# A change to a kernel

A Trainium2 kernel in raw Bass. Each change is traced through the code before it is run; then its result is given, and at the end why.

## The inputs

From the reference program:

~~~python
kernel_name = 'mk_decoder_postln_d1_seqx_r4_99ec3c'
~~~

The reference program's inputs, by name, type and shape:

~~~text
x: float32 [4, 1024, 256]
ctx_768: float32 [4, 64, 192]
mask_BxS2_bf1: bool [4, 64]
L0_attn_norm1_w: float32 [256]
L0_attn_norm2_w: float32 [256]
L0_attn_in_proj_w: float32 [1024, 256]
L0_attn_in_proj_b: float32 [1024]
L0_attn_conv_w: float32 [512, 1, 4]
L0_attn_conv_b: float32 [512]
L0_attn_x_proj_w: float32 [96, 512]
L0_attn_dt_proj_w: float32 [512, 64]
L0_attn_dt_proj_b: float32 [512]
L0_attn_A_log: float32 [512, 16]
L0_attn_D_ssm: float32 [512]
L0_attn_out_proj_w: float32 [256, 512]
L0_attn_out_proj_b: float32 [256]
L0_attn_proj_write_w: float32 [256, 256]
L0_attn_proj_read_w: float32 [256, 256]
L0_attn_decay: float32 []
L0_xattn_Wq: float32 [256, 256]
L0_xattn_Wk: float32 [192, 256]
L0_xattn_Wv: float32 [192, 256]
L0_xattn_Wo: float32 [256, 256]
L0_ffn_Wg: float32 [256, 8]
L0_ffn_bg: float32 [8]
L0_ffn_W1: float32 [8, 256, 1024]
L0_ffn_b1: float32 [8, 1024]
L0_ffn_W2: float32 [8, 1024, 256]
L0_ffn_b2: float32 [8, 256]
L0_ffn_gamma: float32 [256]
L0_ffn_beta: float32 [256]
~~~

## The kernel

This version passes the check below. Parts that the changes do not touch are left out, as marked.

~~~python
from contextlib import ExitStack
import numpy as np
import concourse.bass as bass
from concourse import mybir
ALU = mybir.AluOpType
ACT = mybir.ActivationFunctionType
AX = mybir.AxisListType
F32 = mybir.dt.float32
I32 = mybir.dt.int32
U32 = mybir.dt.uint32
U8 = mybir.dt.uint8
P = 128
# ... lines 13 to 18 left out
RING = 4
BANK = 512
def offsets(stages):
    at, first = 0, {}
    for name, count in stages:
        first[name] = at
        at += count
    return first, at
def decoder_layer(nc, x, ctxT, ctx_mask, norm1_w, norm2_w, in_wT, in_b, conv_w, conv_b, xp_wT, dt_wT, dt_b,
                  A_log, D_ssm, out_wT, out_b, write_wT, read_wT, decay, Wq, Wk, Wv, Wo,
                  Wg, bg, W1, b1, W2, b2, gamma, beta, out):
    B, T, D = x.shape
    DI = out_wT.shape[0]
    NS = A_log.shape[2]
    R = dt_wT.shape[0]
    TAPS = conv_w.shape[2]
    CD, M = ctxT.shape[1], ctxT.shape[2]
    HEADS = 16
    HD = D // HEADS
    E = Wg.shape[1]
    HID = W1.shape[2]
    TT = T // P
    KD = D // P
    KI = DI // P
    HALF = T // 2
    JT = HALF // P
    KH = HID // P
    CH = B * T // BANK
    NT = B * T // P
    CP = CD // 2
    VW = HD + 1
# ... lines 50 to 55 left out
    MEM_S = [(i, h) for i in range(TT) for h in range(2) if (h + 1) * JT > i]
# ... lines 57 to 67 left out
    def bank_a(stage, j):
        return (OFF_A[stage] + j) % RING
# ... lines 70 to 77 stand in the diff
        def sem(name):
            return ctx.enter_context(nc.semaphore(name))
# ... lines 80 to 85 stand in the diff
        out_w_sb = sb("out_w_sb", [P, KI, D])
        xp_w_sb = sb("xp_w_sb", [P, KI, R + 2 * NS])
        dt_w_sb = sb("dt_w_sb", [R, DI])
        write_w_sb = sb("write_w_sb", [P, KD, D])
        read_w_sb = sb("read_w_sb", [P, KD, D])
# ... lines 91 to 122 left out
        def carve(n):
            at[0] += n
            assert at[0] <= WORDS, at
            return arena[:, at[0] - n:at[0]]
        xin = carve(TT * D).rearrange("p (t d) -> p t d", d=D)
        x1 = carve(TT * D).rearrange("p (t d) -> p t d", d=D)
        base = carve(TT * D).rearrange("p (t d) -> p t d", d=D)
# ... lines 130 to 163 left out
        attT = h_flat[:, KD * T:2 * KD * T].rearrange("p (k t) -> p k t", k=KD)
        prob = da_flat[:, 0:2 * 2 * BANK].rearrange("p (u n c) -> p u n c", u=2, n=2)
        probT = da_flat[:, 2 * 2 * BANK:4 * 2 * BANK].rearrange("p (u n c) -> p u n c", u=2, n=2)
        att = pre_flat[:, 0:2 * D].rearrange("p (u d) -> p u d", u=2)
        kblk = pre_flat[:, 1024:1024 + KD * 8 * M].rearrange("p (k h m) -> p k h m", k=KD, h=8)
# ... lines 169 to 194 stand in the diff
        beta_sb = sb("beta_sb", [P, D])
# ... lines 196 to 201 stand in the diff
        wv_sb = gate[0:CP, 2, 0:2 * D].rearrange("p (c d) -> p c d", c=2)
        w_loaded = sem("w_loaded")
        x_loaded = sem("x_loaded")
        act_full, act_drained = sem("act_full"), sem("act_drained")
        dve_full, dve_drained = sem("dve_full"), sem("dve_drained")
        consts_step = sem("consts_step")
        consts_ready = sem("consts_ready")
# ... lines 209 to 234 left out
        ln_done = sem("ln_done")
        blocks_ready = sem("blocks_ready")
# ... lines 237 to 256 stand in the diff
        def unit(b, m, s, half):
            return b * (2 * UNITS) + s * 2 + (m * UNITS + half)
        def score_job(t, n):
# ... lines 260 to 270 stand in the diff
            (out_w_sb[:, :, :], out_wT.rearrange("(k p) f -> p k f", p=P)),
            (xp_w_sb[:, :, :], xp_wT.rearrange("(k p) f -> p k f", p=P)),
            (dt_w_sb[:, :], dt_wT),
            (write_w_sb[:, :, :], write_wT.rearrange("(k p) f -> p k f", p=P)),
            (read_w_sb[:, :, :], read_wT.rearrange("(k p) f -> p k f", p=P)),
# ... lines 276 to 285 left out
            (out_b_sb[:, :], out_b.rearrange("(a n) -> a n", a=1).broadcast_to([P, D])),
            (lng[:, 0:1], decay.rearrange("(a n) -> a n", a=1).broadcast_to([P, 1])),
            (mask_u8[:, :, :], ctx_mask.rearrange("(a b) m -> a b m", a=1)),
            (wk_sb[:, :, :], Wk.rearrange("(c p) f -> p c f", p=CP)),
# ... lines 290 to 302 stand in the diff
            sp.dma_start(xin, x[0].rearrange("(t p) d -> p t d", p=P)).then_inc(x_loaded, 16)
            for dst, src in loads:
                sp.dma_start(dst, src).then_inc(w_loaded, 16)
# ... lines 306 to 330 stand in the diff
                sp.dma_start(out_v[:, q * TT:(q + 1) * TT, :], acc[:, q * TT:(q + 1) * TT, :]).then_inc(stored, 16)
# ... lines 332 to 350 stand in the diff
                               base=M - 1, pattern=[[0, 1]], channel_multiplier=-1).then_inc(consts_ready, 1)
            pool.affine_select(out=pairmask[:, 1:2], in_=pairmask[:, 1:2], compare_op=ALU.is_ge, fill=0.0,
                               base=-M, pattern=[[0, 1]], channel_multiplier=1).then_inc(consts_ready, 1)
            pool.wait_ge(act_setup, 5)
            pool.affine_select(out=strip[:, :], in_=strip[:, :], compare_op=ALU.is_ge, fill=0.0, base=-1,
                               pattern=[[1, T]], channel_multiplier=-1).then_inc(consts_ready, 1)
            pool.sem_inc(g_ready, JT + 1)
            with pool.Fori(0, B) as b:
                for m in range(2):
# ... lines 360 to 375 left out
                    with pool.Fori(0, NS) as s:
                        for half in range(2):
# ... lines 378 to 381 left out
                            for j in range(JT):
                                pool.tensor_scalar(g[:, half, j, :], uT[:, half * JT + j, :], bcol[:, half, j:j + 1],
                                                   1.0, ALU.mult, ALU.mult).then_inc(g_ready, 1)
                pool.wait_ge(dve_drained, job_d(b, "mo1", TT // 2) + RING)
                pool.wait_ge(sum01, b + 1)
                pool.tensor_tensor(base[:, :, :], base[:, :, :], o2[:, :, :], ALU.add).then_inc(base_ready, 1)
# ... lines 388 to 393 stand in the diff
            act.wait_ge(eps_ready, 2)
# ... lines 395 to 400 left out
            act.activation(lng[:, 3:4], lng[:, 2:3], ACT.Ln, bias=1.0).then_inc(act_setup, 1)
            act.wait_ge(dve_setup, 4)
            act.activation(strip[:, :], strip[:, :], ACT.Exp, scale=lng[:, 5:6]).then_inc(act_setup, 1)
            def drain(job, bank, dst, width=BANK, func=ACT.Copy, **kw):
                act.wait_ge(act_full, job + 1)
                act.activation(dst, psA[:, bank, 0:width], func, **kw).then_inc(act_drained, 1)
# ... lines 407 to 474 left out
            with act.Fori(0, B) as b:
# ... lines 476 to 488 left out
                def rest_of(t):
                    for n in range(2):
                        drain(job_a(b, "probs", 3 * t + n), bank_a("probs", 3 * t + n), probT[:, t % 2, n, :])
                    act.wait_ge(act_full, job_a(b, "probs", 3 * t + 2) + 1)
                    act.activation(attT[:, :, t * P:(t + 1) * P], psA[:, bank_a("probs", 3 * t + 2), 0:KD * P]
                                   .rearrange("p (k t) -> p k t", k=KD), ACT.Copy).then_inc(act_drained, 1)
# ... lines 495 to 499 left out
                root_of(rt[:, :], aggr[:, :, 1], 1.0, (ln_stats, b * (4 * TT) + 4 * TT))
# ... lines 501 to 524 stand in the diff
        def _(pe):
            def claim_a(job):
                pe.wait_ge(act_drained, job + 1)
            def claim_d(job):
                pe.wait_ge(dve_drained, job + 1)
            def turn(b, stage, src):
                for j in range(2 * KD):
                    k, half = j // 2, j % 2
                    claim_a(job_a(b, stage, j))
                    for t in range(JT):
                        mm = pe.transpose(psA[:, bank_a(stage, j), t * P:(t + 1) * P],
                                          src[:, half * JT + t, k * P:(k + 1) * P], ident[:, :])
                    mm.then_inc(act_full, 1)
            def product(out_ap, pairs):
                for i, (lhs, rhs) in enumerate(pairs):
                    mm = pe.matmul(out_ap, lhs, rhs, start=i == 0, stop=i == len(pairs) - 1)
                return mm
            def token_rows(bank, ps, t0, lhs, rhs, tiles):
                for r in range(2):
                    mm = product(ps[:, bank, r * D:(r + 1) * D],
# ... lines 545 to 551 stand in the diff
                    .then_inc(dve_full, 1)
            for j in range(B // 2):
                claim_d(KD + j)
                for r in range(2):
                    mm = product(psD[:, KD + j, r * D:(r + 1) * D],
                                 [(ctx_sb[:, c, 2 * j + r, :], wv_sb[:, c, :]) for c in range(2)])
                mm.then_inc(dve_full, 1)
            def mamba(b, m):
# ... lines 560 to 562 left out
                pe.wait_ge(act_drained, job_a(b, f"xnT{m}", 2 * KD) + RING)
# ... lines 564 to 575 left out
                for j in range(2):
                    claim_a(job_a(b, f"bc{m}", j))
                    for t in range(JT):
                        mm = product(psA[:, bank_a(f"bc{m}", j), t * 2 * NS:(t + 1) * 2 * NS],
# ... lines 580 to 637 left out
            with pe.Fori(0, B) as b:
# ... lines 639 to 687 left out
                def weigh(t):
                    for n in range(2):
                        pe.wait_ge(expo, b * (2 * TT) + (2 * t + n + 1))
                        claim_a(job_a(b, "probs", 3 * t + n))
                        for q in range(4):
                            mm = pe.transpose(psA[:, bank_a("probs", 3 * t + n), q * P:(q + 1) * P],
# ... lines 694 to 697 left out
                    for q in range(HEADS // 2):
                        mm = pe.matmul(psD[:, bank_d("score", out_job(t)), q * 2 * VW:(q + 1) * 2 * VW],
# ... lines 700 to 702 left out
                def turn_heads(t):
                    pe.wait_ge(dve_drained, job_d(b, "score", out_job(t)) + 1 + RING)
                    claim_a(job_a(b, "probs", 3 * t + 2))
                    for k in range(KD):
                        mm = pe.transpose(psA[:, bank_a("probs", 3 * t + 2), k * P:(k + 1) * P],
# ... lines 708 to 716 left out
                for j in range(TT // 2):
                    claim_d(job_d(b, "wo", j))
                    token_rows(bank_d("wo", j), psD, 2 * j, attT, wo_sb, KD).then_inc(dve_full, 1)
            pe.wait_ge(x2_loaded, 16)
            for j in range(KD * CH):
                k, c = j % KD, j // KD
                claim_a(END_A + j)
                for t in range(4):
                    mm = pe.transpose(psA[:, j % RING, t * P:(t + 1) * P], x2[:, 4 * c + t, k * P:(k + 1) * P], ident[:, :])
                mm.then_inc(act_full, 1)
            pe.wait_ge(act_drained, END_A + KD * CH + RING)
            for j in range(4):
                claim_d(END_D + j)
                for t in range(8):
# ... lines 731 to 773 stand in the diff
            dve.sem_inc(scanned, KI + 1)
# ... lines 775 to 781 stand in the diff
            dve.tensor_scalar(lng[:, 4:5], lng[:, 0:1], -1.0, 0.0, ALU.mult, ALU.max).then_inc(dve_setup, 1)
            dve.wait_ge(act_setup, 4)
            dve.tensor_scalar(negA[:, :, :], alog_sb[:, :, :], -1.0, None, ALU.mult).then_inc(dve_setup, 1)
            dve.wait_ge(dve_setup, 3)
# ... lines 786 to 792 stand in the diff
            for j in range(B // 2):
                dve.wait_ge(dve_full, KD + j + 1)
                dve.tensor_copy(vdup[:, 2 * j:2 * j + 2, :].rearrange("p b d -> p (b d)"), psD[:, KD + j, :])\
                   .then_inc(dve_drained, 1)
            def mamba(b, m):
# ... lines 798 to 801 left out
                dve.reciprocal(rs[:, :], rt[:, :]).then_inc(inverse, 1)
# ... lines 803 to 905 left out
            with dve.Fori(0, B) as b:
# ... lines 907 to 934 left out
                def less_max(t):
                    for n in range(2):
                        j = score_job(t, n)
                        bank = psD[:, bank_d("score", j), :].rearrange("p (h m) -> p h m", h=8)
# ... lines 939 to 946 left out
                def normalise(t):
                    bank = psD[:, bank_d("score", out_job(t)), 0:HEADS * VW].rearrange("p (h d) -> p h d", h=HEADS)
# ... lines 949 to 961 left out
                for j in range(TT // 2):
                    dve.wait_ge(dve_full, job_d(b, "wo", j) + 1)
                    dve.tensor_tensor(base[:, 2 * j:2 * j + 2, :].rearrange("p t d -> p (t d)"),
                                      psD[:, bank_d("wo", j), :],
                                      xa[:, 2 * j:2 * j + 2, :].rearrange("p t d -> p (t d)"), ALU.add)\
                       .then_inc(dve_drained, 1)
                dve.wait_ge(dve_drained, job_d(b, "wo", TT // 2) + RING)
                layer_norm(b, 1, base, x2_out)
            for j in range(4):
                dve.wait_ge(dve_full, END_D + j + 1)
                dve.tensor_tensor(logit[:, 8 * j:8 * j + 8, :], psD[:, (END_D + j) % RING, 0:8 * E]
# ... lines 973 to 1027 stand in the diff
                n += 1
                ins.then_inc(fin_step, 1)
            def norm(q, r):
                for t in range(TT):
                    fin(dve.bn_stats(fstats[:, q % 2, t, :], acc[:, q * TT + t, :]))
                dve.wait_ge(fin_step, n)
# ... lines 1034 to 1036 left out
                fin(dve.reciprocal(frt[:, q % 2, r, :], frt[:, q % 2, r, :]))
                dve.wait_ge(fin_step, n)
                for t in range(TT):
                    fin(dve.tensor_scalar(acc[:, q * TT + t, :], acc[:, q * TT + t, :], faggr[:, q % 2, t, 0:1],
                                          frt[:, q % 2, r, t:t + 1], ALU.subtract, ALU.mult))
# ... lines 1042 to 1047 stand in the diff
                fin(dve.tensor_tensor(rows, rows, beta_sb[:, :].unsqueeze(1).broadcast_to([P, TT, D]), ALU.add))
                dve.wait_ge(fin_step, n)
                fin(dve.tensor_tensor(rows, rows, x2[:, q * TT:(q + 1) * TT, :], ALU.add))
                dve.wait_ge(fin_step, n)
                norm(q, 1)
                assert n == FIN_PER * (q + 1)
def _layouts(np, a):
    def vec(v):
        return v.reshape(-1, 128).T
    def rows(v):
        return v.reshape(v.shape[0] // 128, 128, -1).transpose(1, 0, 2)
    return {
# ... lines 1060 to 1063 left out
        "xp_wT": a["L0_attn_x_proj_w"].T, "dt_wT": a["L0_attn_dt_proj_w"].T, "dt_b": vec(a["L0_attn_dt_proj_b"]),
        "A_log": rows(a["L0_attn_A_log"]), "D_ssm": vec(a["L0_attn_D_ssm"]),
        "out_wT": a["L0_attn_out_proj_w"].T, "out_b": a["L0_attn_out_proj_b"],
        "write_wT": a["L0_attn_proj_write_w"].T, "read_wT": a["L0_attn_proj_read_w"].T,
# ... lines 1068 to 1074 stand in the diff
    import numpy as _np
    import concourse.bacc as _bacc
# ... lines 1077 to 1089 left out
~~~

## The check

Each version is built for the chip and then run in the instruction-level simulator with its race detector on. The run must end, and the outputs must be finite and agree with the reference within bounds. A version can fail by a data race, a semaphore race, a deadlock, NaN or inf, wrong values, a read of memory that it has not written, or a refusal by the build. The simulator fills memory that was never written with NaN and refuses most reads of bytes that still belong to an earlier tile.

## Change 1, to the kernel above

~~~diff
--- before.py
+++ after.py
@@ -70,8 +70,8 @@
     def bank_d(stage, j):
         return (OFF_D[stage] + j) % RING
     END_A, END_D = B * PER_A, SETUP_D + B * PER_D
-    OFF_FA, PRE_FA = offsets([("x2T", KD * CH), ("combT", NT // 4)])
-    OFF_FD, PRE_FD = offsets([("logits", 4), ("b2", NT // 2)])
+    TILES = 2 * B * T // P + E
+    STEPS = B * T // P
     with ExitStack() as ctx:
         def sb(name, shape, dt=F32):
             return ctx.enter_context(nc.sbuf_tensor(name, shape, dt))
@@ -80,6 +80,8 @@
         psA = ctx.enter_context(nc.psum_tensor("psA", [P, RING, BANK], F32))
         psD = ctx.enter_context(nc.psum_tensor("psD", [P, RING, BANK], F32))
         x2_dram = nc.dram_tensor("x2_dram", (NT, P, D), F32, kind="Internal").ap()
+        xs_dram = nc.dram_tensor("xs_dram", ((TILES + 1) * P, D), F32, kind="Internal").ap()
+        ys_dram = nc.dram_tensor("ys_dram", (TILES * P, D), F32, kind="Internal").ap()
         ident = sb("ident", [P, P])
         ones = sb("ones", [P, P])
         in_w_sb = sb("in_w_sb", [P, KD, 2 * DI])
@@ -169,26 +171,38 @@
         vblk = pre_flat[:, 2048:2048 + HEADS * VW].rearrange("p (q r d) -> p q r d", r=2, d=VW)
         at[0] = 0
         x2 = carve(NT * D).rearrange("p (t d) -> p t d", d=D)
-        acc = carve(NT * D).rearrange("p (t d) -> p t d", d=D)
-        x2T = carve(NT * D).rearrange("p (k t) -> p k t", k=KD)
+        ys = carve(TILES * D).rearrange("p (t d) -> p t d", d=D)
+        ys_flat = ys.rearrange("p t d -> p (t d)")
+        tile_in = carve(D)
+        x2T = ys_flat[:, 0:NT * D].rearrange("p (k t) -> p k t", k=KD)
+        picked = ys_flat[:, 0:2 * NT * D].rearrange("p (r t d) -> p r t d", r=2, d=D)
         w1_sb = carve(2 * KD * HID).rearrange("p (u k f) -> p u k f", u=2, k=KD)
-        w2_flat = carve(2 * KH * D)
-        w2_sb = w2_flat.rearrange("p (u k f) -> p u k f", u=2, k=KH)
-        hT_flat = carve(KH * BANK)
-        hT = hT_flat.rearrange("p (k t) -> p k t", k=KH)
-        combT = hT_flat[0:E, 0:NT * P]
+        w2_sb = carve(2 * KH * D).rearrange("p (u k f) -> p u k f", u=2, k=KH)
+        b1_sb = carve(2 * HID).rearrange("p (u f) -> p u f", u=2)
+        b2_sb = carve(2 * D).rearrange("p (u f) -> p u f", u=2)
+        hid = carve(HID)
+        act_hid = carve(HID)
+        hidT = carve(HID).rearrange("p (k t) -> p k t", k=KH)
+        tileT = carve(KD * P).rearrange("p (k t) -> p k t", k=KD)
         small = in_w_sb[:, :, :].rearrange("p k f -> p (k f)")
-        logit = small[:, 0:NT * E].rearrange("p (t e) -> p t e", e=E)
-        top = small[:, NT * E:2 * NT * E].rearrange("p (t e) -> p t e", e=E)
-        topi = small[:, 2 * NT * E:3 * NT * E].bitcast(U32).rearrange("p (t e) -> p t e", e=E)
-        comb = small[:, 3 * NT * E:4 * NT * E].rearrange("p (t e) -> p t e", e=E)
-        hot = small[:, 4 * NT * E:5 * NT * E].rearrange("p (t e) -> p t e", e=E)
-        topf = small[:, 5 * NT * E:6 * NT * E].rearrange("p (t e) -> p t e", e=E)
-        rest = small[:, 6 * NT * E:7 * NT * E].rearrange("p (k t) -> p k t", k=8)
+        small2 = out_w_sb[:, :, :].rearrange("p k f -> p (k f)")
+        def by_expert(words, n):
+            return words[:, n * NT * E:(n + 1) * NT * E].rearrange("p (t e) -> p t e", e=E)
+        logit, top, topf, sel1, sel2, sel, cum = (by_expert(small, n) for n in range(7))
+        topi = by_expert(small, 7).bitcast(U32)
+        place, total, weighed = (by_expert(small2, n) for n in range(3))
+        rest = small2[:, 3 * NT * E:4 * NT * E].rearrange("p (k t) -> p k t", k=8)
+        over = write_w_sb[:, 0, :].rearrange("p (e j) -> p e j", e=E)
+        steps = write_w_sb[:, 1, :].rearrange("p (e j) -> p e j", e=E)
+        steps_i = read_w_sb[:, 1, :].bitcast(I32).rearrange("p (e j) -> p e j", e=E)
+        count = read_w_sb[:, 0, 0:E]
+        ends = read_w_sb[:, 0, E:2 * E]
+        firsts = read_w_sb[:, 0, 2 * E:3 * E]
+        bound = sb("bound", [P, E + 1], I32)
+        slot = sb("slot", [P, 2, NT], U32)
+        below = sb("below", [P, P])
         wg_sb = sb("wg_sb", [P, KD, E])
         bg_sb = sb("bg_sb", [P, E])
-        b1_sb = sb("b1_sb", [P, E, KH])
-        b2_sb = sb("b2_sb", [E, D])
         expert_id = sb("expert_id", [P, E])
         expert_i = sb("expert_i", [P, E], I32)
         gamma_sb = sb("gamma_sb", [P, D])
@@ -196,6 +210,8 @@
         fstats = sb("fstats", [P, 2, TT, 6])
         faggr = sb("faggr", [P, 2, TT, 2])
         frt = sb("frt", [P, 2, 2, TT])
+        zeros = sb("zeros", [P, 4 * D])
+        acc = picked[:, 0]
         iota_i = base[:, 0:T // D, :].rearrange("p t d -> p (t d)").bitcast(I32)
         ctx_sb = gate[0:CP, 0, 0:2 * B * 2 * M].rearrange("p (c b m) -> p c b m", c=2, b=B)
         wk_sb = gate[0:CP, 1, 0:2 * D].rearrange("p (c d) -> p c d", c=2)
@@ -237,20 +253,35 @@
         score_max = sem("score_max")
         expo = sem("expo")
         sum_inv = sem("sum_inv")
-        mix_ready = sem("mix_ready")
         route_step = sem("route_step")
-        w1_loaded = [sem("w1_loaded0"), sem("w1_loaded1")]
-        w2_loaded = [sem("w2_loaded0"), sem("w2_loaded1")]
+        gap_exp = sem("gap_exp")
+        routed = sem("routed")
+        steps_ready = sem("steps_ready")
+        xs_zeroed = sem("xs_zeroed")
+        xs_sorted = sem("xs_sorted")
+        xs_loaded = sem("xs_loaded")
+        w_ready = [sem("w_ready0"), sem("w_ready1")]
+        tileT_full = sem("tileT_full")
+        tileT_ready = sem("tileT_ready")
+        hid_full = sem("hid_full")
+        hid_ready = sem("hid_ready")
+        gelu_ready = sem("gelu_ready")
+        turn_full = sem("turn_full")
+        hidT_ready = sem("hidT_ready")
+        y_full = sem("y_full")
+        y_ready = sem("y_ready")
+        y_stored = sem("y_stored")
+        picked_in = [sem(f"picked_in{q}") for q in range(B)]
         x2_stored = sem("x2_stored")
         x2_loaded = sem("x2_loaded")
         eps_ready = sem("eps_ready")
         expert_ready = sem("expert_ready")
-        gap_exp = sem("gap_exp")
         fin_step = sem("fin_step")
         fin_root = sem("fin_root")
         fin_pool = sem("fin_pool")
         stored = sem("stored")
         waits_passed = sem("waits_passed")
+        CONSTS = 10
         UNITS = 2 * NS
         def alone(engine):
             engine.sem_inc(waits_passed, 1)
@@ -260,11 +291,10 @@
             return n if t == 0 else 3 * t - 1 + n
         def out_job(t):
             return 3 * t + 4 if t + 1 < TT else 3 * TT - 1
-        ROUTE_TOP = 2 * NT
-        ROUTE_DIFF = ROUTE_TOP + 2
-        ROUTE_ALL = ROUTE_DIFF + 5
+        GAP_STEP = NT + 1
+        SEL_STEP = GAP_STEP + NT + 4
         FIN_NORM = 3 * TT + 1
-        FIN_PER = 2 * FIN_NORM + 3
+        FIN_PER = TT + TT + 2 * FIN_NORM + 3
         block = ctx.enter_context(nc.Block())
         loads = [
             (in_w_sb[:, :, :], in_wT.rearrange("(k p) f -> p k f", p=P)),
@@ -290,13 +320,20 @@
             (wv_sb[:, :, :], Wv.rearrange("(c p) f -> p c f", p=CP)),
             (wg_sb[:, :, :], Wg.rearrange("(k p) f -> p k f", p=P)),
             (bg_sb[:, :], bg.rearrange("(a n) -> a n", a=1).broadcast_to([P, E])),
-            (b2_sb[:, :], b2),
             (gamma_sb[:, :], gamma.rearrange("(a n) -> a n", a=1).broadcast_to([P, D])),
             (beta_sb[:, :], beta.rearrange("(a n) -> a n", a=1).broadcast_to([P, D])),
-            (b1_sb[:, :, :], b1),
         ] + [(ctx_sb[:, :, b, r * M:(r + 1) * M], ctxT[b].rearrange("(c p) m -> p c m", p=CP))
              for b in range(B) for r in range(2)]
         LOADED = 16 * len(loads)
+        def load_expert(engine, e, r):
+            one = bass.ds(e, 1)
+            engine.dma_start(w1_sb[:, r, :, :], W1[one].rearrange("a (k p) f -> p (a k) f", p=P)).then_inc(w_ready[r], 16)
+            engine.dma_start(w2_sb[:, r, :, :], W2[one].rearrange("a (k p) f -> p (a k) f", p=P)).then_inc(w_ready[r], 16)
+            engine.dma_start(b1_sb[:, r, :], b1[one, :].broadcast_to([P, HID])).then_inc(w_ready[r], 16)
+            engine.dma_start(b2_sb[:, r, :], b2[one, :].broadcast_to([P, D])).then_inc(w_ready[r], 16)
+        def expert_tiles(engine, e):
+            return (engine.value_load(bound[0:1, bass.ds(e, 1)], min_val=0, max_val=TILES - 1),
+                    engine.value_load(bound[0:1, bass.ds(e + 1, 1)], min_val=1, max_val=TILES))
         @block.sync
         def _(sp):
             sp.sem_inc(x2_stored, 16)
@@ -306,25 +343,31 @@
             def keep_x2(b):
                 sp.wait_ge(ln_done, b * (2 * TT) + 2 * TT)
                 sp.dma_start(x2_dram[bass.ds(b * TT, TT)].rearrange("t p d -> p t d"), x2_out).then_inc(x2_stored, 16)
+            sp.wait_ge(consts_ready, 1)
+            rows = xs_dram.rearrange("(p r) d -> p (r d)", p=P)
+            for c in range(-(-(TILES + 1) // 4)):
+                lo, hi = c * 4 * D, min((c + 1) * 4 * D, (TILES + 1) * D)
+                sp.dma_start(rows[:, lo:hi], zeros[:, 0:hi - lo]).then_inc(xs_zeroed, 16)
+            rows = ys_dram[(TILES - E) * P:TILES * P, :].rearrange("(p r) d -> p (r d)", p=P)
+            for c in range(E // 4):
+                sp.dma_start(rows[:, c * 4 * D:(c + 1) * 4 * D], zeros[:, :]).then_inc(xs_zeroed, 16)
             with sp.Fori(0, B - 1) as b:
                 sp.wait_ge(sum01, b + 1)
                 sp.dma_start(xin, x[bass.ds(b + 1, 1)].rearrange("a (t p) d -> p (a t) d", p=P))\
                   .then_inc(x_loaded, 16)
                 keep_x2(b)
             keep_x2(B - 1)
-            for e in range(2):
-                sp.dma_start(w1_sb[:, e, :, :], W1[e].rearrange("(k p) f -> p k f", p=P)).then_inc(w1_loaded[e], 16)
-                sp.dma_start(w2_sb[:, e, :, :], W2[e].rearrange("(k p) f -> p k f", p=P)).then_inc(w2_loaded[e], 16)
             sp.wait_ge(x2_stored, 16 * B + 16)
             sp.dma_start(x2, x2_dram.rearrange("t p d -> p t d")).then_inc(x2_loaded, 16)
-            with sp.Fori(1, E // 2) as pair:
-                for r in range(2):
-                    e = pair * 2
-                    sp.wait_ge(dve_full, e * (CH * 2) + (END_D + PRE_FD + (r - 1) * CH * 2))
-                    sp.dma_start(w1_sb[:, r, :, :], W1[bass.ds(e + r, 1)].rearrange("a (k p) f -> p (a k) f", p=P))\
-                      .then_inc(w1_loaded[r], 16)
-                    sp.dma_start(w2_sb[:, r, :, :], W2[bass.ds(e + r, 1)].rearrange("a (k p) f -> p (a k) f", p=P))\
-                      .then_inc(w2_loaded[r], 16)
+            sp.wait_ge(xs_sorted, 16 * 2 * NT)
+            sp.wait_ge(routed, 1)
+            sp.dma_start(tile_in, xs_dram[0:P, :]).then_inc(xs_loaded, 16)
+            tiles = sp.value_load(bound[0:1, E:E + 1], min_val=E, max_val=TILES)
+            with sp.Fori(0, tiles) as i:
+                sp.wait_ge(tileT_full, i + 2)
+                sp.wait_ge(xs_loaded, i * 16 + 16)
+                alone(sp)
+                sp.dma_start(tile_in, xs_dram[bass.ds(i * P + P, P), :]).then_inc(xs_loaded, 16)
             out_v = out.rearrange("b (t p) d -> p (b t) d", p=P)
             for q in range(B):
                 sp.wait_ge(fin_step, FIN_PER * (q + 1))
@@ -332,19 +375,22 @@
             sp.wait_ge(stored, 16 * B)
         @block.gpsimd
         def _(pool):
-            step = 0
+            pool.memset(zeros[:, :], 0.0).then_inc(consts_ready, 1)
             pool.memset(ident[:, :], 0.0).then_inc(consts_step, 1)
             pool.memset(ones[:, :], 1.0).then_inc(consts_ready, 1)
             pool.memset(headmask[:, :], 1.0 / float(HD) ** 0.5).then_inc(consts_step, 1)
             pool.memset(pairmask[:, :], 1.0).then_inc(consts_step, 1)
+            pool.memset(below[:, :], 1.0).then_inc(consts_step, 1)
             pool.iota(iota_i, pattern=[[1, T]], base=-1, channel_multiplier=-1).then_inc(consts_ready, 1)
             pool.iota(expert_i[:, :], pattern=[[1, E]], base=0, channel_multiplier=0).then_inc(consts_ready, 1)
-            pool.wait_ge(consts_step, 3)
+            pool.wait_ge(consts_step, 4)
+            pool.affine_select(out=below[:, :], in_=below[:, :], compare_op=ALU.is_ge, fill=0.0, base=-1,
+                               pattern=[[1, P]], channel_multiplier=-1).then_inc(consts_ready, 1)
             pool.affine_select(out=ident[:, :], in_=ident[:, :], compare_op=ALU.not_equal, fill=1.0, base=0,
                                pattern=[[-1, P]], channel_multiplier=1).then_inc(consts_ready, 1)
             pool.affine_select(out=headmask[:, :], in_=headmask[:, :], compare_op=ALU.is_ge, fill=0.0, base=0,
                                pattern=[[-HD, 8]], channel_multiplier=1).then_inc(consts_step, 1)
-            pool.wait_ge(consts_step, 4)
+            pool.wait_ge(consts_step, 5)
             pool.affine_select(out=headmask[:, :], in_=headmask[:, :], compare_op=ALU.is_ge, fill=0.0, base=HD - 1,
                                pattern=[[HD, 8]], channel_multiplier=-1).then_inc(consts_ready, 1)
             pool.affine_select(out=pairmask[:, 0:1], in_=pairmask[:, 0:1], compare_op=ALU.is_ge, fill=0.0,
@@ -388,6 +434,38 @@
                 pool.wait_ge(base_ready, b * 2 + 1)
                 alone(pool)
                 pool.tensor_scalar(base[:, :, :], base[:, :, :], SHRINK, 1.0, ALU.mult, ALU.mult).then_inc(base_ready, 1)
+            pool.wait_ge(xs_zeroed, 16 * (-(-(TILES + 1) // 4) + E // 4))
+            pool.wait_ge(x2_loaded, 16)
+            pool.iota(steps_i, pattern=[[0, E], [P, STEPS]], base=0, channel_multiplier=0).then_inc(steps_ready, 1)
+            for e in range(2):
+                load_expert(pool, e, e)
+            pool.wait_ge(routed, 1)
+            for r in range(2):
+                for t in range(NT):
+                    pool.indirect_dma_start(xs_dram, bass.IndirectOffsetOnAxis(slot[:, r, t:t + 1], 0), x2[:, t, :], None)\
+                        .then_inc(xs_sorted, 16)
+            def keep_results(e):
+                first, end = expert_tiles(pool, e)
+                with pool.Fori(first, end) as i:
+                    pool.wait_ge(y_ready, i + 2)
+                    alone(pool)
+                    pool.dma_start(ys_dram[bass.ds(i * P, P), :], ys[:, bass.ds(i, 1), :].rearrange("p o d -> p (o d)"))\
+                        .then_inc(y_stored, 16)
+                return end
+            with pool.Fori(0, E // 2 - 1) as pair:
+                for r in range(2):
+                    end = keep_results(pair * 2 + r)
+                    pool.wait_ge(y_ready, end + 1)
+                    alone(pool)
+                    load_expert(pool, pair * 2 + (r + 2), r)
+            for e in range(E - 2, E):
+                tiles = keep_results(e)
+            pool.wait_ge(y_stored, tiles * 16)
+            alone(pool)
+            for t in range(NT):
+                for r in range(2):
+                    pool.indirect_dma_start(picked[:, r, t, :], None, ys_dram, bass.IndirectOffsetOnAxis(slot[:, r, t:t + 1], 0))\
+                        .then_inc(picked_in[t // TT], 16)
         @block.scalar
         def _(act):
             act.sem_inc(act_drained, RING)
@@ -501,24 +579,27 @@
             for j in range(KD * CH):
                 k, c = j % KD, j // KD
                 drain(END_A + j, j % RING, x2T[:, k, c * BANK:(c + 1) * BANK])
-            act.wait_ge(route_step, ROUTE_DIFF)
+            act.wait_ge(route_step, GAP_STEP)
             act.activation(rest[:, 1, :], rest[:, 0, :], ACT.Exp).then_inc(gap_exp, 1)
-            for j in range(NT // 4):
-                n = END_A + OFF_FA["combT"] + j
-                act.wait_ge(act_full, n + 1)
-                act.activation(combT[:, j * BANK:(j + 1) * BANK], psA[0:E, n % RING, :], ACT.Copy).then_inc(act_drained, 1)
-            act.wait_ge(dve_full, END_D + PRE_FD)
-            with act.Fori(0, E) as e:
-                with act.Fori(0, CH) as c:
-                    job = (e * CH + c) * KH + (END_A + PRE_FA)
-                    act.wait_ge(dve_full, (e * CH + c) * 2 + (END_D + PRE_FD))
-                    for k in range(KH):
-                        act.wait_ge(act_full, job + (k + 1))
-                        act.activation(hT[:, k, :], psA[:, k % RING, :], ACT.Gelu, bias=b1_sb[:, bass.ds(e, 1), k]
-                                       ).then_inc(act_drained, 1)
+            act.sem_inc(tileT_ready, 1)
+            def tile_turned(i):
+                act.wait_ge(tileT_full, i + 2)
+                act.activation(tileT, psA[:, 0, 0:KD * P].rearrange("p (k t) -> p k t", k=KD), ACT.Copy)\
+                   .then_inc(tileT_ready, 1)
+            tile_turned(0)
+            act.wait_ge(routed, 1)
+            with act.Fori(0, E // 2) as pair:
+                for r in range(2):
+                    first, end = expert_tiles(act, pair * 2 + r)
+                    with act.Fori(first, end) as i:
+                        for n in range(2):
+                            act.wait_ge(hid_ready, i * 2 + (n + 3))
+                            act.activation(act_hid[:, n * BANK:(n + 1) * BANK], hid[:, n * BANK:(n + 1) * BANK], ACT.Gelu)\
+                               .then_inc(gelu_ready, 1)
+                        tile_turned(i + 1)
             for q in range(B):
                 for r in range(2):
-                    act.wait_ge(fin_step, FIN_PER * q + r * (FIN_NORM + 3) + 2 * TT)
+                    act.wait_ge(fin_step, FIN_PER * q + 2 * TT + r * (FIN_NORM + 3) + 2 * TT)
                     act.activation(frt[:, q % 2, r, :], faggr[:, q % 2, :, 1], ACT.Sqrt, bias=eps_sb[:, 0:1])\
                        .then_inc(fin_root, 1)
         @block.tensor
@@ -545,7 +626,7 @@
                                  [(lhs[:, k, (t0 + r) * P:(t0 + r + 1) * P], rhs[:, k, :]) for k in range(tiles)])
                 return mm
             pe.wait_ge(w_loaded, LOADED)
-            pe.wait_ge(consts_ready, 8)
+            pe.wait_ge(consts_ready, CONSTS)
             for m in range(KD):
                 claim_d(m)
                 product(psD[:, m, 0:B * M].rearrange("p (b m) -> p b m", b=B), [(wk_sb[:, c, m * P:(m + 1) * P], ctx_sb[:, c, :, 0:M]) for c in range(2)])\
@@ -731,43 +812,47 @@
                     mm = product(psD[:, (END_D + j) % RING, t * E:(t + 1) * E],
                                  [(x2T[:, k, (8 * j + t) * P:(8 * j + t + 1) * P], wg_sb[:, k, :]) for k in range(KD)])
                 mm.then_inc(dve_full, 1)
-            pe.wait_ge(route_step, ROUTE_ALL)
-            for j in range(NT // 4):
-                n = END_A + OFF_FA["combT"] + j
-                claim_a(n)
-                for t in range(4):
-                    mm = pe.transpose(psA[0:E, n % RING, t * P:(t + 1) * P], comb[:, 4 * j + t, :], ident[:, :])
-                mm.then_inc(act_full, 1)
-            pe.wait_ge(act_drained, END_A + PRE_FA + RING)
-            for j in range(NT // 2):
-                n = END_D + OFF_FD["b2"] + j
-                claim_d(n)
-                for r in range(2):
-                    mm = pe.matmul(psD[:, n % RING, r * D:(r + 1) * D], combT[:, (2 * j + r) * P:(2 * j + r + 1) * P],
-                                   b2_sb[:, :], start=True, stop=True)
-                mm.then_inc(dve_full, 1)
+            pe.wait_ge(route_step, SEL_STEP)
+            for j, lhs in enumerate((below, ones)):
+                claim_d(END_D + 4 + j)
+                pe.matmul(psD[:, (END_D + 4 + j) % RING, 0:NT * E], lhs[:, :], sel.rearrange("p t e -> p (t e)"),
+                          start=True, stop=True).then_inc(dve_full, 1)
+            def turn_tile(i):
+                pe.wait_ge(xs_loaded, i * 16 + 16)
+                pe.wait_ge(tileT_ready, i + 1)
+                for k in range(KD):
+                    mm = pe.transpose(psA[:, 0, k * P:(k + 1) * P],
+                                      tile_in[:, k * P:(k + 1) * P], ident[:, :])
+                mm.then_inc(tileT_full, 1)
+            pe.sem_inc(tileT_full, 1)
+            pe.wait_ge(dve_drained, END_D + 6 + RING)
+            pe.wait_ge(act_drained, END_A + KD * CH + RING)
+            turn_tile(0)
             with pe.Fori(0, E // 2) as pair:
                 for r in range(2):
-                    e = pair * 2 + r
-                    pe.wait_ge(w1_loaded[r], pair * 16 + 16)
-                    pe.wait_ge(w2_loaded[r], pair * 16 + 16)
+                    first, end = expert_tiles(pe, pair * 2 + r)
+                    pe.wait_ge(w_ready[r], pair * 64 + 64)
                     alone(pe)
-                    with pe.Fori(0, CH // 2) as c2:
-                        for q in range(2):
-                            chunk = e * CH + (c2 * 2 + q)
-                            job = chunk * KH + (END_A + PRE_FA)
-                            for k in range(KH):
-                                claim_a(job + k)
-                                mm = product(psA[:, k % RING, :],
-                                             [(w1_sb[:, r, i, k * P:(k + 1) * P], x2T[:, i, bass.ds((c2 * 2 + q) * BANK, BANK)])
-                                              for i in range(KD)])
-                                mm.then_inc(act_full, 1)
-                            pe.wait_ge(act_drained, job + (KH + RING))
-                            for j in range(2):
-                                n = chunk * 2 + (END_D + PRE_FD + j)
-                                claim_d(n)
-                                token_rows((END_D + PRE_FD + 2 * q + j) % RING, psD, 2 * j, hT, w2_sb[:, r], KH)\
-                                    .then_inc(dve_full, 1)
+                    with pe.Fori(first, end) as i:
+                        pe.wait_ge(tileT_ready, i + 2)
+                        for n in range(2):
+                            pe.wait_ge(hid_ready, i * 2 + (n + 1))
+                            product(psD[:, n, :], [(tileT[:, k, :], w1_sb[:, r, k, n * BANK:(n + 1) * BANK])
+                                                   for k in range(KD)]).then_inc(hid_full, 1)
+                        turn_tile(i + 1)
+                        pe.wait_ge(y_ready, i + 1)
+                        for n in range(2):
+                            pe.wait_ge(gelu_ready, i * 2 + (n + 1))
+                            pe.wait_ge(hidT_ready, i * 2 + (n + 1))
+                            for k in range(4):
+                                mm = pe.transpose(psA[:, 1 + n, k * P:(k + 1) * P],
+                                                  act_hid[:, (4 * n + k) * P:(4 * n + k + 1) * P], ident[:, :])
+                            mm.then_inc(turn_full, 1)
+                            pe.wait_ge(hidT_ready, i * 2 + (n + 3))
+                            for k in range(4 * n, 4 * n + 4):
+                                mm = pe.matmul(psD[:, 2, 0:D], hidT[:, k, :], w2_sb[:, r, k, :],
+                                               start=k == 0, stop=k == KH - 1)
+                        mm.then_inc(y_full, 1)
         @block.vector
         def _(dve):
             dve.sem_inc(dve_drained, RING)
@@ -775,7 +860,7 @@
             dve.sem_inc(summed, JT + 1)
             dve.memset(eps_sb[:, 0:1], EPS).then_inc(eps_ready, 1)
             dve.memset(eps_sb[:, 1:2], EPS * SHRINK ** 2).then_inc(eps_ready, 1)
-            dve.wait_ge(consts_ready, 3)
+            dve.wait_ge(consts_ready, 4)
             dve.tensor_scalar(strip[:, :], iota_i, 0.0, None, ALU.max).then_inc(dve_setup, 1)
             dve.tensor_copy(expert_id[:, :], expert_i[:, :]).then_inc(expert_ready, 1)
             dve.wait_ge(w_loaded, LOADED)
@@ -786,7 +871,7 @@
             dve.tensor_scalar(lng[:, 5:6], lng[:, 4:5], lng[:, 3:4], -1.0, ALU.add, ALU.mult).then_inc(dve_setup, 1)
             dve.tensor_scalar(mask_row[:, :, :], mask_u8[:, :, :], -1.0, -MASKED, ALU.add, ALU.mult).then_inc(dve_setup, 1)
             dve.wait_ge(expert_ready, 1)
-            dve.wait_ge(consts_ready, 8)
+            dve.wait_ge(consts_ready, CONSTS)
             for m in range(KD):
                 dve.wait_ge(dve_full, m + 1)
                 dve.tensor_copy(kT[:, m, :, :].rearrange("p b m -> p (b m)"), psD[:, m, 0:B * M]).then_inc(dve_drained, 1)
@@ -973,55 +1058,75 @@
                                   .rearrange("p (t e) -> p t e", e=E),
                                   bg_sb[:, :].unsqueeze(1).broadcast_to([P, 8, E]), ALU.add).then_inc(dve_drained, 1)
             dve.wait_ge(dve_drained, END_D + 4 + RING)
+            route = 0
+            def link(ins, wait=True):
+                nonlocal route
+                route += 1
+                ins.then_inc(route_step, 1)
+                if wait:
+                    dve.wait_ge(route_step, route)
             for t in range(NT):
-                dve.max(top[:, t, :], logit[:, t, :]).then_inc(route_step, 1)
+                link(dve.max(top[:, t, :], logit[:, t, :]), wait=t == NT - 1)
+            link(dve.tensor_tensor(rest[:, 0, :], top[:, :, 1], top[:, :, 0], ALU.subtract), wait=False)
+            assert route == GAP_STEP
             for t in range(NT):
-                dve.wait_ge(route_step, NT)
-                dve.max_index(topi[:, t, :], top[:, t, :], logit[:, t, :]).then_inc(route_step, 1)
-            dve.wait_ge(route_step, ROUTE_TOP)
-            dve.tensor_copy(topf[:, :, 0:2], topi[:, :, 0:2]).then_inc(route_step, 1)
-            dve.tensor_tensor(rest[:, 0, :], top[:, :, 1], top[:, :, 0], ALU.subtract).then_inc(route_step, 1)
+                link(dve.max_index(topi[:, t, :], top[:, t, :], logit[:, t, :]), wait=t == NT - 1)
+            link(dve.tensor_copy(topf[:, :, 0:2], topi[:, :, 0:2]))
+            for r, dst in enumerate((sel1, sel2)):
+                link(dve.tensor_tensor(dst, topf[:, :, r:r + 1].broadcast_to([P, NT, E]),
+                                       expert_id[:, :].unsqueeze(1).broadcast_to([P, NT, E]), ALU.is_equal))
+            link(dve.tensor_tensor(sel, sel1, sel2, ALU.add))
+            assert route == SEL_STEP
             dve.wait_ge(gap_exp, 1)
-            dve.tensor_scalar(rest[:, 2, :], rest[:, 1, :], 1.0, None, ALU.add).then_inc(route_step, 1)
-            dve.wait_ge(route_step, ROUTE_DIFF + 1)
-            dve.reciprocal(rest[:, 3, :], rest[:, 2, :]).then_inc(route_step, 1)
-            dve.wait_ge(route_step, ROUTE_DIFF + 2)
-            dve.tensor_tensor(rest[:, 4, :], rest[:, 1, :], rest[:, 3, :], ALU.mult).then_inc(mix_ready, 1)
-            for r in range(2):
-                dst = comb if r == 0 else hot
-                dve.tensor_tensor(dst[:, :, :], topf[:, :, r:r + 1].broadcast_to([P, NT, E]),
-                                  expert_id[:, :].unsqueeze(1).broadcast_to([P, NT, E]), ALU.is_equal)\
-                   .then_inc(mix_ready, 1)
-            dve.wait_ge(mix_ready, 3)
-            dve.tensor_tensor(comb[:, :, :], comb[:, :, :], rest[:, 3, :].unsqueeze(2).broadcast_to([P, NT, E]),
-                              ALU.mult).then_inc(route_step, 1)
-            dve.tensor_tensor(hot[:, :, :], hot[:, :, :], rest[:, 4, :].unsqueeze(2).broadcast_to([P, NT, E]),
-                              ALU.mult).then_inc(route_step, 1)
-            dve.wait_ge(route_step, ROUTE_DIFF + 4)
-            dve.tensor_tensor(comb[:, :, :], comb[:, :, :], hot[:, :, :], ALU.add).then_inc(route_step, 1)
-            for j in range(NT // 2):
-                n = END_D + OFF_FD["b2"] + j
-                dve.wait_ge(dve_full, n + 1)
-                dve.tensor_tensor(acc[:, 2 * j:2 * j + 2, :].rearrange("p t d -> p (t d)"), psD[:, n % RING, :],
-                                  x2[:, 2 * j:2 * j + 2, :].rearrange("p t d -> p (t d)"), ALU.add).then_inc(dve_drained, 1)
-            dve.wait_ge(dve_drained, END_D + PRE_FD + RING)
-            with dve.Fori(0, E) as e:
-                with dve.Fori(0, CH // 2) as c2:
-                    for q in range(2):
-                        for j in range(2):
-                            n = (e * CH + c2 * 2) * 2 + (END_D + PRE_FD + 2 * q + j)
-                            dve.wait_ge(dve_full, n + 1)
-                            dve.wait_ge(dve_drained, n + 1)
-                            bank = psD[:, (END_D + PRE_FD + 2 * q + j) % RING, :]
-                            for r in range(2):
-                                t = c2 * 8 + (4 * q + 2 * j + r)
-                                last = dve.scalar_tensor_tensor(
-                                    acc[:, bass.ds(t, 1), :].rearrange("p o d -> p (o d)"), bank[:, r * D:(r + 1) * D],
-                                    comb[:, bass.ds(t, 1), bass.ds(e, 1)].rearrange("p o q -> p (o q)"),
-                                    acc[:, bass.ds(t, 1), :].rearrange("p o d -> p (o d)"),
-                                    op0=ALU.mult, op1=ALU.add)
-                            last.then_inc(dve_drained, 1)
-            dve.wait_ge(dve_drained, END_D + PRE_FD + E * CH * 2 + RING)
+            link(dve.tensor_scalar(rest[:, 2, :], rest[:, 1, :], 1.0, None, ALU.add))
+            link(dve.reciprocal(rest[:, 3, :], rest[:, 2, :]))
+            link(dve.tensor_tensor(rest[:, 4, :], rest[:, 1, :], rest[:, 3, :], ALU.mult))
+            dve.wait_ge(steps_ready, 1)
+            link(dve.tensor_copy(steps, steps_i))
+            for j, dst in enumerate((place, total)):
+                dve.wait_ge(dve_full, END_D + 5 + j)
+                dve.tensor_copy(dst.rearrange("p t e -> p (t e)"), psD[:, (END_D + 4 + j) % RING, 0:NT * E])\
+                   .then_inc(dve_drained, 1)
+            dve.wait_ge(dve_drained, END_D + 6 + RING)
+            for e in range(E):
+                link(dve.tensor_tensor_scan(cum[:, :, e], ones[:, 0:NT], total[:, :, e], 0.0, ALU.mult, ALU.add),
+                     wait=e == E - 1)
+            link(dve.tensor_tensor(place, place, cum, ALU.add))
+            link(dve.tensor_tensor(place, place, total, ALU.subtract))
+            link(dve.tensor_tensor(over, cum[:, NT - 1, :].unsqueeze(2).broadcast_to([P, E, STEPS]), steps, ALU.is_gt))
+            link(dve.tensor_reduce(count, over, AX.X, ALU.add))
+            link(dve.tensor_scalar(count, count, 1.0, None, ALU.max))
+            link(dve.tensor_tensor_scan(ends, ones[:, 0:E], count, 0.0, ALU.mult, ALU.add))
+            link(dve.tensor_tensor(firsts, ends, count, ALU.subtract))
+            link(dve.tensor_copy(bound[:, 0:E], firsts), wait=False)
+            link(dve.tensor_copy(bound[:, E:E + 1], ends[:, E - 1:E]), wait=False)
+            link(dve.tensor_scalar(firsts, firsts, float(P), None, ALU.mult))
+            link(dve.tensor_tensor(place, place, firsts.unsqueeze(1).broadcast_to([P, NT, E]), ALU.add))
+            for r, which in enumerate((sel1, sel2)):
+                link(dve.tensor_tensor(weighed, which, place, ALU.mult))
+                link(dve.tensor_reduce(rest[:, 5 + r, :], weighed, AX.X, ALU.add))
+            dve.tensor_copy(slot[:, :, :], rest[:, 5:7, :]).then_inc(routed, 1)
+            dve.sem_inc(hid_ready, 2)
+            dve.sem_inc(hidT_ready, 2)
+            dve.sem_inc(y_ready, 1)
+            dve.wait_ge(routed, 1)
+            with dve.Fori(0, E // 2) as pair:
+                for r in range(2):
+                    first, end = expert_tiles(dve, pair * 2 + r)
+                    dve.wait_ge(w_ready[r], pair * 64 + 64)
+                    alone(dve)
+                    with dve.Fori(first, end) as i:
+                        for n in range(2):
+                            dve.wait_ge(hid_full, i * 2 + (n + 1))
+                            dve.tensor_tensor(hid[:, n * BANK:(n + 1) * BANK], psD[:, n, :],
+                                              b1_sb[:, r, n * BANK:(n + 1) * BANK], ALU.add).then_inc(hid_ready, 1)
+                        for n in range(2):
+                            dve.wait_ge(turn_full, i * 2 + (n + 1))
+                            dve.tensor_copy(hidT[:, 4 * n:4 * n + 4, :].rearrange("p k t -> p (k t)"), psA[:, 1 + n, :])\
+                               .then_inc(hidT_ready, 1)
+                        dve.wait_ge(y_full, i + 1)
+                        dve.tensor_tensor(ys[:, bass.ds(i, 1), :].rearrange("p o d -> p (o d)"), psD[:, 2, 0:D],
+                                          b2_sb[:, r, :], ALU.add).then_inc(y_ready, 1)
             n = 0
             def fin(ins):
                 nonlocal n
@@ -1042,6 +1147,12 @@
                 dve.wait_ge(fin_step, n)
             for q in range(B):
                 rows = acc[:, q * TT:(q + 1) * TT, :]
+                dve.wait_ge(picked_in[q], 2 * TT * 16)
+                for r in range(2):
+                    for t in range(q * TT, (q + 1) * TT):
+                        fin(dve.scalar_tensor_tensor(acc[:, t, :], picked[:, r, t, :], rest[:, 3 + r, t:t + 1],
+                                                     (x2 if r == 0 else acc)[:, t, :], op0=ALU.mult, op1=ALU.add))
+                    dve.wait_ge(fin_step, n)
                 norm(q, 0)
                 fin(dve.tensor_tensor(rows, rows, gamma_sb[:, :].unsqueeze(1).broadcast_to([P, TT, D]), ALU.mult))
                 dve.wait_ge(fin_step, n)
@@ -1068,7 +1179,7 @@
         "decay": a["L0_attn_decay"].reshape(1),
         "Wq": a["L0_xattn_Wq"], "Wk": a["L0_xattn_Wk"], "Wv": a["L0_xattn_Wv"], "Wo": a["L0_xattn_Wo"],
         "Wg": a["L0_ffn_Wg"], "bg": a["L0_ffn_bg"], "W1": a["L0_ffn_W1"],
-        "b1": a["L0_ffn_b1"].reshape(8, 8, 128).transpose(2, 0, 1),
+        "b1": a["L0_ffn_b1"],
         "W2": a["L0_ffn_W2"], "b2": a["L0_ffn_b2"], "gamma": a["L0_ffn_gamma"], "beta": a["L0_ffn_beta"],
     }
 def kernel(**inputs):
~~~

### Trace

1. The diff in order.
- Constants: `TILES`, `STEPS`; `OFF_FA`/`OFF_FD` go.
- DRAM: `xs_dram` and `ys_dram` added.
- Arena: `ys`, `tile_in`, `hid`, `act_hid`, `hidT`, `tileT`, with `x2T` and `picked` aliasing `ys`; routing tables in `in_w_sb`, `out_w_sb`, `write_w_sb`, `read_w_sb`; new `bound`, `slot`, `below`, `zeros`.
- Semaphores for a tile pipeline; `CONSTS = 10`; new `GAP_STEP`, `SEL_STEP`, `FIN_PER`; `load_expert`, `expert_tiles`.
- Sync: zeroing DMAs, tile loads. Pool: constants, scatter, stores, weight loads, gather. Scalar, tensor and vector: routing plus per-tile FFN on psA banks 0-2 and psD banks 0-2. Final stage adds 2·TT combines; host `b1` is unreshaped.

2. Shapes. `token_rows` puts 2·D in one bank, so D = 256 and KD = 2. The logits loop is 4 × 8 tiles, so NT = 32. With E = 8 and HID = 1024 (the old b1 reshape), KH = 8 and TILES = 72. Arena words: 8192 + 18432 + 256 + 4096 + 4096 + 2048 + 512 + 1024·3 + 256 = 40960, against 36864 before. `WORDS` stands in an omitted line, so that assert cannot be evaluated. Other buffers grow by `zeros` 4096 + `below` 512 + about 292 bytes, less about 1280.

3. Routing tables. `by_expert(small, 7)` ends at word 2048; the old code proves only 1792. KD·2·DI with DI = 512 gives 2048, and `small2` then has 1024 words, filled exactly by three tables plus `rest`. That DI is not contradicted by any line. `over` is 8 × 32 = D words, so STEPS fits.

4. Constants. `consts_ready` order on the pool queue: zeros 1, ones 2, iota 3, iota 4, below 5, ident 6, headmask 7, pairmask 8 and 9, strip 10. Sync's wait for 1 can only be met by zeros, because the Trainium skill (PSUM page) gives GpSimd's queue as strict FIFO and no other engine increments this semaphore in the printed lines. Vector's wait for 4 covers both iotas. `consts_step`: four memsets, then headmask makes 5; both waits match.

5. `below` keeps j - p - 1 ≥ 0. As stationary operand its product sums partitions p < m, an exclusive prefix; `ones` gives column totals.

6. Does `route_step` count right? 32 maxima, gap 33 = `GAP_STEP`; 32 indices reach 65; copy 66, sel1 67, sel2 68, sel 69 = 33 + 32 + 4. The gap's unwaited increment is covered by the wait at 65. The tensor engine then writes banks for jobs END_D+4 and +5; `claim_d` needs END_D+5+j, and four drained logits give END_D+4+RING. Vector waits `dve_full` END_D+5+j, one increment each. Matches.

7. Values. Scan along tiles gives inclusive `cum`; place + cum - total is the rank within the expert. `cum > 128j` summed over j gives ceil(c/128), at least 1. `ends` is its prefix; at least 64 and at most 72 tiles result. `firsts` scaled by 128 follows the copy of `firsts` into `bound` with no wait: is the copy overtaken? Vector issues the two in order, the later write after the earlier read of the same elements, so the copy is likely not overtaken; no wait stands between them. `slot` holds exact integers below 2^24.

8. Who sees `bound` before reading? Sync, scalar, pool and vector wait `routed`. The tensor engine has no such wait; yet `turn_tile(0)` waits `xs_loaded` 16, and sync issues that load after `routed`. The bound copies were waited through `route_step` before the slot copy. Closed transitively.

9. DRAM. xs_dram has 73 rows per partition view; chunks 0..18, the last covering 18432..18688. Plus two ys chunks: 21 DMAs, and pool waits 16·(19+2). Scatters follow that wait. The 64 scatters name distinct rows, since every (token, choice) has its own slot; their common semaphore is only waited at the total 1024. Sync's last prefetch at i = 71 reads row 72·128, inside the spare tile. Padding rows are zeros. Rows of ys for tiles 64..71 that no tile fills were zeroed.

10. Tile pipeline, i = 0. `tileT_full` starts 1, turn 0 makes 2; scalar waits 2 and raises `tileT_ready` 1→2; tensor waits 2. `hid_ready` starts 2: products need 1 and 2, vector makes 3 and 4, scalar waits 3 and 4. `gelu_ready` 1, 2; `hidT_ready` starts 2, transposes need 1, 2, matmuls 3, 4. `y_ready` starts 1; matmul needs 1, vector makes 2, pool waits 2. Trip i = 40: products need 81 and 82, reached exactly after 40 tiles. Last tile: turn(tiles) needs `xs_loaded` 16·tiles+16, which the last sync trip supplies, and scalar drains it. No cycle appears.

11. Can reuse overtake a reader? tile_in is reloaded after `tileT_full` i+2. tileT is rewritten after the turn i+1, issued behind the products on an engine whose matmuls complete in order (the Trainium skill, TensorE page). act_hid is rewritten behind `hid_full` of the next tile, which follows the older transposes. hid is rewritten behind `hid_full`, and tensor had waited `gelu_ready`. psA 0 is scalar's, psA 1-2 vector's, psD 0-2 vector's, each guarded by its return semaphore. The y accumulation keeps bank 2 to itself between start and stop, transposes going to psA.

12. Weights. Four DMAs give 64 per expert; waits are pair·64 + 64. Reload of slot r waits `y_ready` end+1, which is the last tile of that expert, so the waits for the old total have passed. First loads follow `x2_loaded`, after the last `ln_done`. Experts 2..7 are loaded by pair 0..2.

13. Aliases. `ys` overwrites `x2T` only after the logits, drained before routing. `picked` overwrites `ys` tiles 0..63 after `y_stored` reaches tiles·16, where `tiles` is bound[8]; all stores have then landed. No later store remains.

14. Tail. Each q waits 2·TT·16 on its own semaphore, matching 2·TT gathers. Combines add 2·TT counts, `FIN_PER` and the scalar wait both carry them, and r = 1 reads acc after a wait. Weights rest[3], rest[4] are 1/(1+g) and g/(1+g).

15. Weighing. No count, alias or bank breaks on the printed lines. The riskiest access is the 64 unordered scatters into `xs_dram`, closed by distinct slots and the wait for 1024; the gather over `ys`, closed by `y_stored`, is next. Remaining doubt is `WORDS` and the treatment of indirect DMAs. The forecast is that it passes.

Verdict before the run: it passes the check (chance of passing: 69 in 100).

### Result

The version passed the check.

## Why change 1 passed

A near version failed with a data race:

~~~text
RaceCondition: Single-core race (core 0)
READ(read_w_sb) without proper synchronization with prior op WRITE(read_w_sb) which is Pool instruction #1069, but this READ is only synchronized with Pool instructions through #1066.
Prior Instruction I-353 :  PL Iota out=[dt.int32@read_w_sb_set+256:[[512, 128], [1, 256]]] pattern=[[0, 8], [128, 32]] base=0 channel_multiplier=0  update:S[steps_ready]++1
Current Instruction I-3485 :  PE Matmult out=[dt.float32@psD_set:[[2048, 128], [1, 256]]] in=[dt.float32@read_w_sb_set+256:[[512, 128], [1, 256]], dt.float32@arena_set+29710:[[41100, 128], [1, 128]]] start_tensor_calc=False stop_tensor_calc=True tile_size=(128, 128) tile_position=(0, 0) 
~~~

From that version to this one:

~~~diff
--- before.py
+++ after.py
@@ -349,4 +349,7 @@
                 lo, hi = c * 4 * D, min((c + 1) * 4 * D, (TILES + 1) * D)
                 sp.dma_start(rows[:, lo:hi], zeros[:, 0:hi - lo]).then_inc(xs_zeroed, 16)
+            rows = ys_dram[(TILES - E) * P:TILES * P, :].rearrange("(p r) d -> p (r d)", p=P)
+            for c in range(E // 4):
+                sp.dma_start(rows[:, c * 4 * D:(c + 1) * 4 * D], zeros[:, :]).then_inc(xs_zeroed, 16)
             with sp.Fori(0, B - 1) as b:
                 sp.wait_ge(sum01, b + 1)
@@ -357,6 +360,4 @@
             sp.wait_ge(x2_stored, 16 * B + 16)
             sp.dma_start(x2, x2_dram.rearrange("t p d -> p t d")).then_inc(x2_loaded, 16)
-            for e in range(2):
-                load_expert(sp, e, e)
             sp.wait_ge(xs_sorted, 16 * 2 * NT)
             sp.wait_ge(routed, 1)
@@ -434,7 +435,9 @@
                 alone(pool)
                 pool.tensor_scalar(base[:, :, :], base[:, :, :], SHRINK, 1.0, ALU.mult, ALU.mult).then_inc(base_ready, 1)
+            pool.wait_ge(xs_zeroed, 16 * (-(-(TILES + 1) // 4) + E // 4))
+            pool.wait_ge(x2_loaded, 16)
             pool.iota(steps_i, pattern=[[0, E], [P, STEPS]], base=0, channel_multiplier=0).then_inc(steps_ready, 1)
-            pool.wait_ge(xs_zeroed, 16 * -(-(TILES + 1) // 4))
-            pool.wait_ge(x2_loaded, 16)
+            for e in range(2):
+                load_expert(pool, e, e)
             pool.wait_ge(routed, 1)
             for r in range(2):
~~~

The easiest place to break is the table `steps_i`, which the change places in `read_w_sb[:, 1, :]`, weights the decoder layer still uses. Pool's `iota` overwrites them, so every matmul that reads them must finish first.

In the passing version `pool.wait_ge(x2_loaded, 16)` stands before that `iota`. Sync issues the `x2` load only after `x2_stored` reaches 16·B + 16, and the last store is issued by `keep_x2(B - 1)`, which waits for the last `ln_done`. The final layer norm therefore precedes the overwrite. That the blamed matmul feeds that norm is likely; its line is left out.

The near version had the same `iota` ahead of this wait, behind only Pool's own last work on `base`. Its message names the pair: Pool iota I-353 writes `read_w_sb_set+256`, and PE matmul I-3485 reads the same offset. Offset 256 in a 512-word row is `read_w_sb[:, 1, :]`. The read was synchronized with Pool only through #1066, while the iota is #1069, so the weights could already be replaced by step numbers.

The deciding rule comes from the message: accesses by two engines to the same bytes, at least one of them a write, need an ordering. The Trainium skill's overview likewise says that engines are ordered only by semaphores. The near version on a chip: not run.

The trace in hindsight. The outcome was right, but its main reason missed the real risk. Step 1 lists routing tables in `read_w_sb`, and step 3 checks only that tables fit the buffers they reuse; no step asks whether the layer's matmuls have finished with those weights before the `iota`. Step 12 does use the deciding wait, "First loads follow `x2_loaded`, after the last `ln_done`", but for the weight loads only. Step 15 ranks scatters and gather as riskiest instead.



Step 2 rested on an unseen `WORDS`: the near version's message prints an arena row of 41100 words, against 40960 needed by the carving that the change rewrites, so the assert holds there if `WORDS` is unchanged. Step 3 took DI = 512 without deriving it; `DI = out_wT.shape[0]` and the input list's [256, 512] for `L0_attn_out_proj_w` give it. The pass settles the doubt about indirect DMAs in the simulator only.

To carry over. When a later phase reuses a weight buffer as scratch, check that the wait before its first write, on the writing engine, follows the last matmul that reads those weights.
